# A change to a kernel

A Trainium2 kernel in Tile. Each change is traced through the code before it is run; then its result is given, and at the end why.

## The reference

~~~python
import numpy as np
import jax
import jax.numpy as jnp
def _softmax(x, axis=-1):
    return jax.nn.softmax(x, axis=axis)
def _gelu(x):
    return jax.nn.gelu(x, approximate=True)
def _silu(x):
    return jax.nn.silu(x)
def _sigmoid(x):
    return jax.nn.sigmoid(x)
def _layernorm(x, axis=-1, eps=1e-5):
    m = jnp.mean(x, axis=axis, keepdims=True)
    v = jnp.var(x, axis=axis, keepdims=True)
    return (x - m) / jnp.sqrt(v + eps)
def _scatter_add(tgt, idx, src, axis=0):
    return tgt.at[idx].add(src)
def _segment_sum(src, seg, n):
    return jax.ops.segment_sum(src, seg, n)
kernel_name = 'mk_gnn_resnorm_d1_gnn_768_125b85'
def setup_inputs(seed: int = 0):
    np.random.seed(seed)
    _w = jnp.asarray
    def _rec_inputs():
        import jax
        import jax.numpy as jnp
        _gk = jax.random.key(seed)
        x = -0.000364 + 1 * jax.random.normal(jax.random.fold_in(_gk, 1), (10000, 768), jnp.float32)
        _s = jax.random.randint(jax.random.fold_in(_gk, 2), (80000,), 0, 10000, jnp.int32)
        _d = jax.random.randint(jax.random.fold_in(_gk, 3), (80000,), 0, 10000, jnp.int32)
        _loop = jnp.arange(10000, dtype=jnp.int32)
        src = jnp.concatenate([_s, _d, _loop])
        dst = jnp.concatenate([_d, _s, _loop])
        _o = jnp.argsort(dst, stable=True)
        src = src[_o]
        dst = dst[_o]
        return x, src, dst
    x, src, dst = _rec_inputs()
    def _L0_gnn_setup():
        import jax, jax.numpy as jnp
        import numpy as np
        N_NODES = 20000
        N_EDGES = 160000
        IN_DIM = 768
        HID = 256
        HEADS = 4
        OUT_DIM = 768
        LN_EPS = 1e-05
        def _add_self_loops(edge_index, n):
            loop = jnp.arange(n, dtype=edge_index.dtype)
            return jnp.concatenate([edge_index, jnp.stack([loop, loop])], axis=1)
        def gat_conv(x, edge_index, W, a_src, a_dst, bias, heads, out_ch, concat):
            n = x.shape[0]
            ei = _add_self_loops(edge_index, n)
            src, dst = (ei[0], ei[1])
            xl = (x @ W).reshape(n, heads, out_ch)
            alpha_src = jnp.einsum('nhc,hc->nh', xl, a_src)
            alpha_dst = jnp.einsum('nhc,hc->nh', xl, a_dst)
            e = jax.nn.leaky_relu(alpha_src[src] + alpha_dst[dst], 0.2)
            m = jax.ops.segment_max(e, dst, num_segments=n)
            e = jnp.exp(e - m[dst])
            s = jax.ops.segment_sum(e, dst, num_segments=n)
            alpha = e / (s[dst] + 1e-16)
            msg = xl[src] * alpha[:, :, None]
            out = jax.ops.segment_sum(msg, dst, num_segments=n)
            out = out.reshape(n, heads * out_ch) if concat else out.mean(axis=1)
            return out + bias
        def layer_norm(x, g, b):
            mu = jnp.mean(x, axis=-1, keepdims=True)
            var = jnp.var(x, axis=-1, keepdims=True)
            return (x - mu) * jax.lax.rsqrt(var + LN_EPS) * g + b
        key = jax.random.key(seed)
        ks = jax.random.split(key, 16)
        s = 0.02
        HC = HID * HEADS
        return {'x': jax.random.normal(ks[0], (N_NODES, IN_DIM), jnp.float32), 'edge_index': jax.random.randint(ks[1], (2, N_EDGES), 0, N_NODES, jnp.int64 if jax.config.jax_enable_x64 else jnp.int32), 'W1': jax.random.normal(ks[2], (IN_DIM, HC), jnp.float32) * s, 'a_src1': jax.random.normal(ks[3], (HEADS, HID), jnp.float32) * s, 'a_dst1': jax.random.normal(ks[4], (HEADS, HID), jnp.float32) * s, 'b1': jnp.zeros((HC,), jnp.float32), 'g1': jnp.ones((HC,), jnp.float32), 'be1': jnp.zeros((HC,), jnp.float32), 'Wr1': jax.random.normal(ks[5], (IN_DIM, HC), jnp.float32) * s, 'br1': jnp.zeros((HC,), jnp.float32), 'W2': jax.random.normal(ks[6], (HC, OUT_DIM), jnp.float32) * s, 'a_src2': jax.random.normal(ks[7], (1, OUT_DIM), jnp.float32) * s, 'a_dst2': jax.random.normal(ks[8], (1, OUT_DIM), jnp.float32) * s, 'b2': jnp.zeros((OUT_DIM,), jnp.float32), 'g2': jnp.ones((OUT_DIM,), jnp.float32), 'be2': jnp.zeros((OUT_DIM,), jnp.float32), 'Wr2': jax.random.normal(ks[9], (HC, OUT_DIM), jnp.float32) * s, 'br2': jnp.zeros((OUT_DIM,), jnp.float32)}
    _L0_gnn_all = _L0_gnn_setup()
    _L0_gnn_in = {k: v for k, v in _L0_gnn_all.items() if k in ('W1', 'a_src1', 'a_dst1', 'b1', 'g1', 'be1', 'Wr1', 'br1', 'W2', 'a_src2', 'a_dst2', 'b2', 'g2', 'be2', 'Wr2', 'br2', )}
    del _L0_gnn_all
    return {
        "x": x,
        "src": src,
        "dst": dst,
        "L0_gnn_W1": _L0_gnn_in["W1"],
        "L0_gnn_a_src1": _L0_gnn_in["a_src1"],
        "L0_gnn_a_dst1": _L0_gnn_in["a_dst1"],
        "L0_gnn_b1": _L0_gnn_in["b1"],
        "L0_gnn_g1": _L0_gnn_in["g1"],
        "L0_gnn_be1": _L0_gnn_in["be1"],
        "L0_gnn_Wr1": _L0_gnn_in["Wr1"],
        "L0_gnn_br1": _L0_gnn_in["br1"],
        "L0_gnn_W2": _L0_gnn_in["W2"],
        "L0_gnn_a_src2": _L0_gnn_in["a_src2"],
        "L0_gnn_a_dst2": _L0_gnn_in["a_dst2"],
        "L0_gnn_b2": _L0_gnn_in["b2"],
        "L0_gnn_g2": _L0_gnn_in["g2"],
        "L0_gnn_be2": _L0_gnn_in["be2"],
        "L0_gnn_Wr2": _L0_gnn_in["Wr2"],
        "L0_gnn_br2": _L0_gnn_in["br2"],
    }
def reference(x, src, dst, L0_gnn_W1, L0_gnn_a_src1, L0_gnn_a_dst1, L0_gnn_b1, L0_gnn_g1, L0_gnn_be1, L0_gnn_Wr1, L0_gnn_br1, L0_gnn_W2, L0_gnn_a_src2, L0_gnn_a_dst2, L0_gnn_b2, L0_gnn_g2, L0_gnn_be2, L0_gnn_Wr2, L0_gnn_br2):
    import jax
    import jax.numpy as jnp
    def _L0_gnn_ref(x, edge_index, W1, a_src1, a_dst1, b1, g1, be1, Wr1, br1, W2, a_src2, a_dst2, b2, g2, be2, Wr2, br2):
        import jax, jax.numpy as jnp
        import numpy as np
        N_NODES = 20000
        N_EDGES = 160000
        IN_DIM = 768
        HID = 256
        HEADS = 4
        OUT_DIM = 768
        LN_EPS = 1e-05
        def _add_self_loops(edge_index, n):
            loop = jnp.arange(n, dtype=edge_index.dtype)
            return jnp.concatenate([edge_index, jnp.stack([loop, loop])], axis=1)
        def gat_conv(x, edge_index, W, a_src, a_dst, bias, heads, out_ch, concat):
            n = x.shape[0]
            ei = _add_self_loops(edge_index, n)
            src, dst = (ei[0], ei[1])
            xl = (x @ W).reshape(n, heads, out_ch)
            alpha_src = jnp.einsum('nhc,hc->nh', xl, a_src)
            alpha_dst = jnp.einsum('nhc,hc->nh', xl, a_dst)
            e = jax.nn.leaky_relu(alpha_src[src] + alpha_dst[dst], 0.2)
            m = jax.ops.segment_max(e, dst, num_segments=n)
            e = jnp.exp(e - m[dst])
            s = jax.ops.segment_sum(e, dst, num_segments=n)
            alpha = e / (s[dst] + 1e-16)
            msg = xl[src] * alpha[:, :, None]
            out = jax.ops.segment_sum(msg, dst, num_segments=n)
            out = out.reshape(n, heads * out_ch) if concat else out.mean(axis=1)
            return out + bias
        def layer_norm(x, g, b):
            mu = jnp.mean(x, axis=-1, keepdims=True)
            var = jnp.var(x, axis=-1, keepdims=True)
            return (x - mu) * jax.lax.rsqrt(var + LN_EPS) * g + b
        h0 = x
        h = gat_conv(x, edge_index, W1, a_src1, a_dst1, b1, HEADS, HID, True)
        h = layer_norm(h, g1, be1)
        h = jax.nn.relu(h)
        h = h + (h0 @ Wr1 + br1)
        h1 = h
        h = gat_conv(h, edge_index, W2, a_src2, a_dst2, b2, 1, OUT_DIM, False)
        h = layer_norm(h, g2, be2)
        h = h + (h1 @ Wr2 + br2)
        return h
    edge_index = jnp.stack([src, dst])
    x = _layernorm(x + _L0_gnn_ref(x, edge_index, L0_gnn_W1, L0_gnn_a_src1, L0_gnn_a_dst1, L0_gnn_b1, L0_gnn_g1, L0_gnn_be1, L0_gnn_Wr1, L0_gnn_br1, L0_gnn_W2, L0_gnn_a_src2, L0_gnn_a_dst2, L0_gnn_b2, L0_gnn_g2, L0_gnn_be2, L0_gnn_Wr2, L0_gnn_br2), axis=-1)
    return x
~~~

## The kernel

This version passes the check below. Parts that the changes do not touch are left out, as marked.

~~~python
import itertools
import math
from contextlib import ExitStack, contextmanager
import concourse.bass as bass
import concourse.tile as tile
from concourse import mybir
from concourse._compat import with_exitstack
from concourse.bass import ds
from concourse.masks import make_identity
F32 = mybir.dt.float32
I32 = mybir.dt.int32
BF16 = mybir.dt.bfloat16
AF = mybir.ActivationFunctionType
OP = mybir.AluOpType
AX = mybir.AxisListType
P = 128
BANK = 512
# ... lines 18 to 25 left out
G = 4
RING1 = 29
RING2 = 41
LEAD = 3
QUAD = 32
# ... lines 31 to 50 left out
def gnn_kernel(ctx, tc, x, x_cols, src, dst, src_col, dst_col, W1, a_src1, a_dst1, b1, g1, be1, Wr1, br1,
# ... lines 52 to 56 left out
    C1, C2 = H1 * DH1, H2 * DH2
    R1, R2 = C1 + 2 * H1 + 1, C2 + 2 * H2
    NT = -(-N // P)
    NP = NT * P
    NCH = src_col.shape[1]
    NA = dst.shape[0] // (P * P)
    CAPS = slot_counts(N, n_edges)
    SLOTS = CAPS
    TURNS = list(range(NT - 1, -1, -2))
    TURNS += sorted(set(range(NT)) - set(TURNS))
    FIRST, TOTAL = [0] * NT, 0
    for t in TURNS:
        FIRST[t], TOTAL = TOTAL, TOTAL + SLOTS[t]
    WAVES = [(n - 1) // G for n in SLOTS]
    SINGLE = sum(n - G * w for n, w in zip(SLOTS, WAVES))
    COLUMN, ALONE, WAVE = [0] * TOTAL, [0] * NT, [0] * NT
    a = w = 0
    for t in TURNS:
        ALONE[t], WAVE[t], u = a, w, SLOTS[t] - G * WAVES[t]
# ... lines 76 to 78 left out
    PSUM = bass.MemoryType.PSUM
    K0, K1 = D0 // P, C1 // P
# ... lines 81 to 88 left out
    consts = ctx.enter_context(tc.tile_pool(name="consts", bufs=1))
    ps_big = ps_tr = None
    @contextmanager
    def psum_for_products():
        nonlocal ps_big, ps_tr
        with tc.tile_pool(name="ps_big", bufs=2, space=PSUM) as ps_big, \
                tc.tile_pool(name="ps_tr", bufs=2, space=PSUM) as ps_tr:
            yield
    ident = consts.tile([P, P], F32, name="ident")
# ... lines 98 to 103 left out
    slots = consts.tile([P, TOTAL], I32, name="slots")
    order = consts.tile([P, NT], I32, name="order")
    loops = consts.tile([P, NT], F32, name="loops")
    fits = consts.tile([1, 1], I32, name="fits")
    lift = consts.tile([P, 1], F32, name="lift")
# ... lines 109 to 131 left out
        p = (pool or ps_big).tile([P, 2 * BANK], F32, name="big")
# ... lines 133 to 158 left out
    def prepare():
        with tc.tile_pool(name="prep", bufs=1, side="right") as pool, \
                tc.tile_pool(name="prep2", bufs=2, side="right") as pool2:
# ... lines 162 to 175 left out
            last = pool.tile([P, NA], F32, name="last")
# ... lines 177 to 183 left out
            NB = NT + 1
# ... lines 185 to 189 left out
            at = pool.tile([P, NB], I32, name="at")
# ... lines 191 to 232 left out
            before = pool.tile([P, NT + 1, D], BF16, name="before")
# ... lines 234 to 276 left out
            for j in range(0, NT, W):
# ... lines 278 to 282 left out
                nc.vector.tensor_tensor(place[:, :m], p[:, :m * D].rearrange("p (m d) -> p m d", d=D),
                                        base[:, None, :].to_broadcast([P, m, D]), op=OP.add)
                nc.vector.tensor_mul(place[:, :m], place[:, :m], hot[:, j:j + m, :])
                nc.vector.reduce_sum(rank[:, j:j + m], place[:, :m], axis=AX.X)
                nc.vector.tensor_copy(to[:, j:j + m], rank[:, j:j + m])
                if j // W % 2:
                    write(known)
                    known = j + m
                    yield
            while written < NT:
                write(NT)
                yield
            yield
            sorted_ = pool.tile([P, NT, 4], I32, name="sorted_")
            others = [pool.tile([P, NT, 4], I32, name=n) for n in ("rows", "nxt", "info")]
            with nc.allow_non_contiguous_dma(reason="16 bytes a node"):
                for to, d in zip([sorted_] + others, order_d):
                    nc.sync.dma_start(to, d.rearrange("(t p) f -> p t f", p=P))
                    yield
                nc.vector.tensor_scalar(less_rank, rank, -1.0, None, op0=OP.mult)
                nc.sync.dma_start(table1[:NP, R1 - 1:].rearrange("(p j) r -> p (j r)", p=P), less_rank)
                yield
# ... lines 305 to 316 left out
            def listed(t, window):
# ... lines 318 to 320 left out
                have, got, eq = (pool2.tile(shape, F32, name=n, bufs=1)[:, :m, :k] for n in ("have", "got", "eq"))
                nc.vector.tensor_tensor(have, node[:, None, :k].to_broadcast(v),
                                        filled[:, t:t + m, None].to_broadcast(v), op=OP.is_lt)
                nc.vector.tensor_tensor(eq, window, named[:, t:t + m, None].to_broadcast(v), op=OP.is_equal)
                nc.vector.tensor_mul(eq, eq, have)
                nc.vector.tensor_mul(eq, eq, far[:, None, :k].to_broadcast(v))
                nc.vector.tensor_reduce(loop[:, t:t + m], eq, axis=AX.X, op=OP.min)
                nc.vector.scalar_tensor_tensor(got, window, float(-NP), have, op0=OP.add, op1=OP.mult)
                nc.vector.tensor_tensor(have, far[:, None, :k].to_broadcast(v),
                                        loop[:, t:t + m, None].to_broadcast(v), op=OP.is_ge)
# ... lines 331 to 333 left out
                for i in range(m):
                    f = FIRST[t + i]
                    for c, d, q in runs(f + 1, f + SLOTS[t + i]):
                        nc.vector.tensor_scalar_add(slots[:, c:d], got[:, i, q - f - 1:q - f - 1 + d - c],
                                                    float(NP))
                    c = COLUMN[f]
                    nc.vector.tensor_copy(slots[:, c:c + 1], order[:, t + i:t + i + 1])
            asked = []
            for t in range(0, NT, LISTS):
                m, k = min(LISTS, NT - t), max(CAPS[t], 2)
                window = pool2.tile([P, LISTS, CAPS[0]], I32, name="window", bufs=3)[:, :m, :k]
                for i in range(m):
                    nc.gpsimd.indirect_dma_start(
                        out=window[:, i, :], out_offset=None, in_=src,
                        in_offset=bass.IndirectOffsetOnAxis(ap=begin[:, t + i:t + i + 1], axis=0))
# ... lines 349 to 351 left out
                yield
            yield
            for r in asked:
                listed(*r)
            nc.vector.tensor_scalar(loop, loop, 0.0, None, op0=OP.is_lt)
            nc.vector.tensor_scalar_add(loops, loop, 1.0)
            room = pool.tile([P, NT], F32, name="room")
            t = 0
            while t < NT:
                u = next((u for u in range(t, NT) if CAPS[u] != CAPS[t]), NT)
                nc.vector.memset(room[:, t:u], float(CAPS[t] - 1))
                t = u
            nc.vector.tensor_add(room, room, loop)
            nc.vector.tensor_sub(room, filled, room)
            nc.vector.reduce_max(wrong[:, 2:3], room, axis=AX.X)
            worst = pool.tile([P, 1], F32, name="worst")
            nc.vector.reduce_max(worst, wrong, axis=AX.X)
            yield
            p = ps_tr.tile([P, BANK // P, P], F32, name="tr")
            nc.tensor.transpose(p[:, 0, :], worst.to_broadcast([P, P]), ident)
            nc.vector.reduce_max(wrong[:, 0:1], p[:, 0, :], axis=AX.X)
            nc.vector.tensor_scalar(fits, wrong[0:1, 0:1], 0.0, None, op0=OP.is_le)
    def gather(to, table, index, **more):
        nc.gpsimd.indirect_dma_start(out=to, out_offset=None, in_=table,
                                     in_offset=bass.IndirectOffsetOnAxis(ap=index, axis=0), **more)
    def divided(small, h_, acc, total, bias, heads, dh):
        inv = small.tile([P, heads], F32, name="inv")
        nc.vector.tensor_scalar(inv, total, 1e-16, None, op0=OP.add)
        nc.vector.reciprocal(inv, inv)
        for h in range(heads):
            s = slice(h * dh, (h + 1) * dh)
            if bias is None:
                nc.vector.tensor_scalar(h_[:, s], acc[:, s], inv[:, h:h + 1], None, op0=OP.mult)
            else:
                nc.vector.scalar_tensor_tensor(h_[:, s], acc[:, s], inv[:, h:h + 1], bias[:, s],
                                               op0=OP.mult, op1=OP.add)
    class Ring:
        def __init__(self, pool, table, row, size, own, index, more=0):
# ... lines 390 to 397 stand in the diff
                elif q < self.size or self.own:
                    gather(self.slot(q)[:, :self.row], self.table[:, :], self.index(q))
                else:
                    gather(self.slot(q)[:, :self.row], self.table[:, :], self.index(q), bounds_check=NP - 1,
                           oob_is_err=False)
                self.issued = q + 1
        def slot(self, q):
            return self.rows[:, q % self.size, :]
        def parts(self, lo, hi):
            while lo < hi:
                r = lo % self.size
                m = min(hi - lo, self.size - r)
                yield lo, lo + m, self.rows[:, r:r + m, :]
                lo += m
    def logits(small, ring, lo, hi, ad, heads, c, top=None):
        n = hi - lo
        e = small.tile([P, ring.size, heads], F32, name="e")[:, :n]
        for a, b, rows in ring.parts(lo, hi):
            nc.vector.tensor_tensor(e[:, a - lo:b - lo], rows[:, :, c + heads:c + 2 * heads],
                                    ad[:, None, :].to_broadcast([P, b - a, heads]), op=OP.add)
        leaky(e, e)
        new = small.tile([P, heads], F32, name="new")
        nc.vector.reduce_max(new, e.rearrange("p k h -> p h k"), axis=AX.X)
        if top is not None:
            nc.vector.tensor_max(new, new, top)
        nc.vector.tensor_tensor(e, e, new[:, None, :].to_broadcast([P, n, heads]), op=OP.subtract)
        nc.scalar.activation(e, e, AF.Exp)
        for a, b, rows in ring.parts(lo, hi):
            for i, j, q in runs(a, b):
                nc.vector.tensor_scalar(slots[:, i:j], rows[:, q - a:q - a + j - i, R1 - 1], -1.0, float(NP),
                                        op0=OP.mult, op1=OP.min)
            nc.vector.memset(rows[:, :, c + heads:], -BIG)
        return e, new
    def normalised(small, e, heads, t):
        doubled(e, t)
        total = small.tile([P, heads], F32, name="total")
        nc.vector.reduce_sum(total, e.rearrange("p k h -> p h k"), axis=AX.X)
        nc.vector.tensor_scalar(total, total, 1e-16, None, op0=OP.add)
        nc.vector.reciprocal(total, total)
        nc.vector.tensor_mul(e, e, total[:, None, :].to_broadcast([P, e.shape[1], heads]))
    def doubled(e, t):
        nc.vector.tensor_scalar(e[:, 0], e[:, 0], loops[:, TURNS[t]:TURNS[t] + 1], None, op0=OP.mult)
    def multiply(row, e, dh):
        for h in range(e.shape[1]):
            s = slice(h * dh, (h + 1) * dh)
            nc.scalar.activation(row[:, s], row[:, s], AF.Copy, scale=e[:, h:h + 1])
    def weigh(acc, row, e, dh, shared=False):
        if shared:
            c = e.shape[1] * dh
            nc.vector.tensor_add(acc[:, :c], acc[:, :c], row[:, :c])
            return
        for h in range(e.shape[1]):
            s = slice(h * dh, (h + 1) * dh)
            nc.vector.scalar_tensor_tensor(acc[:, s], row[:, s], e[:, h:h + 1], acc[:, s],
                                           op0=OP.mult, op1=OP.add)
    def attend_parts(small, ring, acc, h_, ad, bias, heads, dh, t, summed):
        c = heads * dh
        groups = -(-SLOTS[t] * 2 // ring.size)
        cuts = [FIRST[t] + SLOTS[t] * g // groups for g in range(groups + 1)]
        top = total = None
        nc.vector.memset(acc[:, :c], 0.0)
        for lo, hi in zip(cuts, cuts[1:]):
            e, new = logits(small, ring, lo, hi, ad, heads, c, top)
            if lo == FIRST[t]:
                doubled(e, t)
            part = small.tile([P, heads], F32, name="part")
            nc.vector.reduce_sum(part, e.rearrange("p k h -> p h k"), axis=AX.X)
            if top is not None:
                fade = small.tile([P, heads], F32, name="fade")
                nc.vector.tensor_sub(fade, top, new)
                nc.scalar.activation(fade, fade, AF.Exp)
                for h in range(heads):
                    s = slice(h * dh, (h + 1) * dh)
                    nc.vector.tensor_scalar(acc[:, s], acc[:, s], fade[:, h:h + 1], None, op0=OP.mult)
                nc.vector.tensor_mul(fade, total, fade)
                nc.vector.tensor_add(part, part, fade)
            top, total = new, part
            sums, m = summed(lo, e)
            for q in range(lo + m, hi):
                shared = q >= lo + m + (hi - lo - m) // 3
                if shared:
                    multiply(ring.slot(q), e[:, q - lo], dh)
                weigh(acc, ring.slot(q), e[:, q - lo], dh, shared=shared)
            nc.vector.tensor_add(acc[:, :c], acc[:, :c], sums[:, :c])
            ring.fetch(hi + ring.size)
# ... lines 483 to 485 left out
    def deviation(small, parts):
        st = small.tile([P, len(parts), 6], F32, name="st")
        for j, a in enumerate(parts):
# ... lines 489 to 494 left out
    def scaled(to, parts, mean_and_deviation, g, b):
        mean, inv = mean_and_deviation
        c = 0
        for a in parts:
            d = c + a.shape[1]
            nc.vector.scalar_tensor_tensor(to[:, c:d], a, mean, g[:, c:d], op0=OP.subtract, op1=OP.mult)
            c = d
        nc.vector.reciprocal(inv, inv)
        nc.vector.scalar_tensor_tensor(to, to, inv, b, op0=OP.mult, op1=OP.add)
# ... lines 504 to 511 left out
    with tc.tile_pool(name="w1", bufs=1) as w1p, tc.tile_pool(name="l1", bufs=2) as io, \
# ... lines 513 to 531 left out
        def weight_steps():
# ... lines 533 to 548 left out
            row = io.tile([P, R1], F32, name="row")
# ... lines 550 to 552 left out
        steps = itertools.zip_longest(prepare(), weight_steps())
        for t in range(NT):
            p = product(xTs.pop(t), w1, C1)
            row = io.tile([P, R1], F32, name="row")
# ... lines 557 to 568 left out
        for _ in steps:
            pass
    SLOTS, FIRST, WAVES, ALONE, WAVE = ([v[t] for t in TURNS] for v in (SLOTS, FIRST, WAVES, ALONE, WAVE))
    def nodes(t):
        return order[:, TURNS[t]:TURNS[t] + 1]
    def ordered_layer1():
        with tc.tile_pool(name="b1", bufs=1) as pool, tc.tile_pool(name="small1", bufs=2) as small, \
                tc.tile_pool(name="ps_acc1", bufs=2, space=PSUM) as ps_acc, \
                tc.tile_pool(name="ps_h1", bufs=2, space=PSUM) as ps_half, \
                tc.tile_pool(name="ps_r1", bufs=1, space=PSUM) as ps_r, tc.manual_schedule():
            ring = Ring(pool, table1, R1, RING1, {}, lambda q: slots[:, COLUMN[q]:COLUMN[q] + 1])
            def fetch_x(t):
                xt = pool.tile([P, D0], F32, name="xt")
# ... lines 582 to 597 left out
            xt = fetch_x(0)
# ... lines 599 to 602 left out
            def summed(acc, diagonals, e, q, lo, hi, m):
                for k in range(lo, hi):
                    for i in range(H1):
                        nc.scalar.activation(diagonals[:, k * H1 + i, :], ident, AF.Copy,
                                             scale=e[:, k, i:i + 1])
                for k in range(lo, hi):
                    for i in range(H1):
                        c, d = i * DH1, (i + 1) * DH1
                        nc.tensor.matmul(acc[:, c:d], diagonals[:, k * H1 + i, :], ring.slot(q + k)[:, c:d],
                                         start=(k == 0 and c % BANK == 0),
                                         stop=(k == m - 1 and (d % BANK == 0 or d == C1)),
                                         skip_group_check=True)
            def weights_of(t):
                n, m = SLOTS[t], on_pe(t)
                e, _ = logits(small, ring, FIRST[t], FIRST[t] + n, ring.slot(FIRST[t])[:, C1:C1 + H1], H1, C1)
                yield e
                normalised(small, e, H1, t)
                acc = ps_acc.tile([P, 2 * BANK], F32, name="acc")
# ... lines 621 to 626 left out
            last = None
# ... lines 628 to 630 left out
            def store(t):
                nonlocal full
                row = pool.tile([P, R2], F32, name="row")
# ... lines 634 to 636 left out
                nc.sync.dma_start(table2[TURNS[t] * P:(TURNS[t] + 1) * P, :], row)
# ... lines 638 to 641 left out
            for t in range(NT + 1):
                live, events = t < NT, []
                n = SLOTS[t] if live else 0
                first = done = on_pe(t) if live else 0
                whole = live and n <= ring.size
# ... lines 647 to 649 left out
                def multiplied(upto):
                    nonlocal done
                    while whole and done < min(upto, n):
                        if shared(t, done):
                            multiply(ring.slot(FIRST[t] + done), e[:, done], DH1)
# ... lines 655 to 657 left out
                if last:
                    r_before, means = last
                    stats = deviation(small, pieces(means[:, :C1], BANK))
                for _ in ahead:
                    pass
                if full is not None:
# ... lines 664 to 668 left out
                if last:
                    h = pool.tile([P, C1], F32, name="h")
                    scaled(h, [means[:, :C1]], stats, g1_b, be1_b)
                    nc.vector.scalar_tensor_tensor(h, h, 0.0, r_before[:, :C1], op0=OP.max, op1=OP.add)
# ... lines 673 to 675 left out
                if last:
                    hT = pool.tile([P, K1, P], F32, name="hT")
                    events = [(first + j, move) for j, move in enumerate(halves(hT, h))]
                if live and t:
                    r = product(xT, wr1, C1, ps_r)
                def to_layer2():
                    nonlocal full
                    nc.sync.dma_start(h1_d[t - 1], hT.rearrange("p k n -> p (k n)"))
                    full = []
                    for c in range(0, R2, BANK):
                        q = ps_half.tile([P, BANK], F32, name="half")[:, :min(BANK, R2 - c)]
                        for j in range(K1):
                            nc.tensor.matmul(q, hT[:, j, :], w2[:, j, c:c + q.shape[1]],
                                             start=(j == 0), stop=(j == K1 - 1))
                        full.append((c, q))
                if last:
                    events.append((first + 2, to_layer2))
                def next_x():
                    nonlocal xt
                    xt = fetch_x(t + 1)
                if t + 1 < NT:
                    events.append((first + 2, next_x))
                def due(k):
                    while events and events[0][0] <= k:
                        events.pop(0)[1]()
                if live and not whole:
                    due(n)
                    sums, acc = (ps_acc.tile([P, 2 * BANK], F32, name="acc") for _ in range(2))
                    ad = small.tile([P, H1], F32, name="ad")
                    nc.vector.tensor_copy(ad, ring.slot(FIRST[t])[:, C1:C1 + H1])
                    def some(q, e):
                        m = min(ON_PE1, e.shape[1])
                        diagonals = pool.tile([P, ON_PE1 * H1, P], F32, name="diagonals")
                        summed(sums, diagonals, e, q, 0, m, m)
                        return sums, m
                    h = pool.tile([P, C1], F32, name="h")
                    attend_parts(small, ring, h, acc, ad, None, H1, DH1, t, some)
                ready = []
                ahead = iter(())
                if whole and t + 1 < NT and SLOTS[t + 1] + LEAD <= ring.size:
                    ahead = weights_of(t + 1)
                for k in range(n if whole else 0):
                    multiplied(k + 1 + LEAD)
                    if n - LEAD <= k < n - LEAD + 2:
                        ready += itertools.islice(ahead, 1)
                    if k >= first:
                        weigh(acc, ring.slot(FIRST[t] + k), e[:, k], DH1, shared=shared(t, k))
                    ring.fetch(FIRST[t] + k + 1 + ring.size)
                    due(k)
                due(DEGREES)
                ready += itertools.islice(ahead, max(2 - len(ready), 0))
                last = None
                if live:
                    last = r, acc
            store(NT - 1)
    def ordered_layer2():
        nonlocal ps_big
        with tc.tile_pool(name="b2", bufs=1) as pool, tc.tile_pool(name="small2", bufs=2) as small, \
                tc.tile_pool(name="ps_acc2", bufs=2, space=PSUM) as ps_acc, \
                tc.tile_pool(name="ps_q2", bufs=2, space=PSUM) as ps_big, tc.manual_schedule():
            wr2 = wr1.rearrange("p k n -> p (k n)")[:, :K1 * C2].rearrange("p (k n) -> p k n", n=C2)
            load(wr2, Wr2)
            parts = pieces(w2.rearrange("p k n -> p (k n)")[:, :6 * C1], C1)
            QUADS = [slice(g * QUAD, (g + 1) * QUAD) for g in range(G)]
            wide = pool.tile([P, (TOTAL - SINGLE) // G, G], I32, name="wide")
            narrow = slots[:, SINGLE:].rearrange("p (j s) -> p j s", s=G)
            for s, to in enumerate(QUADS):
                for g, come in enumerate(QUADS):
# ... lines 744 to 754 stand in the diff
            rest, flat = full, ring.rows.rearrange("p k n -> p (k n)")
            def at_end(n):
                nonlocal rest
                rest -= n
                return flat[:, rest:rest + n]
            brT = at_end(C1).rearrange("p (k n) -> p k n", n=P)
            nc.vector.tensor_copy(brT, br1_c[:, :, None].to_broadcast([P, K1, P]))
            firsts = [(at_end(C1), at_end(D0)) for _ in range(min(2, NT))][::-1]
            whole = rest // (R2 + 1)
            assert SLOTS[0] <= whole and NT > 1
            nc.vector.memset(ring.rows[:, :whole, R2], 1.0)
            def fetch_x(t):
                hT, xt = firsts[t] if t < 2 else (parts[t % 2], parts[2 + t % 2][:, :D0])
                nc.sync.dma_start(hT, h1_d[t])
                nc.sync.dma_start(xt, x_d[t])
                return hT.rearrange("p (k n) -> p k n", n=P), xt
            ins = {0: fetch_x(0)}
            ring.fetch(whole)
            adds = [parts[4][:, :C2], parts[5][:, :C2]]
            for to, v in zip(adds, (shift, br2)):
                nc.sync.dma_start(to, bass.AP(tensor=v.tensor, offset=v.offset, ap=[[0, P], [1, C2]]))
            b2_b = spread(pool, b2, "b2", nc.sync)
            ins[1] = fetch_x(1)
            g2_b, be2_b = (spread(pool, v, n, nc.sync) for v, n in ((g2, "g2"), (be2, "be2")))
            nc.vector.tensor_add(b2_b, b2_b, adds[0])
            nc.vector.tensor_add(be2_b, be2_b, adds[1])
            number = pool.tile([P, 1], F32, name="number")
            nc.gpsimd.iota(number, pattern=[[0, 1]], base=0, channel_multiplier=1,
                           allow_small_or_imprecise_dtypes=True)
            quad = pool.tile([P, G], F32, name="quad")
            mask = pool.tile([P, QUAD], F32, name="mask")
            for g, s in enumerate(QUADS):
                nc.vector.tensor_scalar(mask[s], node[s, s], number[s], None, op0=OP.is_equal)
            nc.vector.memset(quad, 0.0)
            for g, s in enumerate(QUADS):
# ... lines 790 to 806 stand in the diff
                    z = QUADS[0]
                    nc.vector.reduce_max(top[z, 0], f[z, :, :G].rearrange("p s g -> p g s"), axis=AX.X)
                    nc.vector.tensor_max(top[z, 0], top[z, 0], f[z, :, G])
                    nc.vector.tensor_add(top[z, 0], top[z, 0], f[z, :, G + 1])
                    nc.vector.tensor_copy(top[z, 1], f[z, :, G + 1])
                    leaky(top[z, 0], top[z, 0])
                    for s in QUADS[1:]:
# ... lines 814 to 876 stand in the diff
                nc.vector.tensor_add(h, h, r[:, :C2])
                mean, inv = deviation(small, pieces(h, C2 // 2))
                yield
                nc.vector.reciprocal(inv, inv)
                less = small.tile([P, 1], F32, name="less")
                nc.vector.scalar_tensor_tensor(less, mean, -1.0, inv, op0=OP.mult, op1=OP.mult)
                nc.scalar.activation(h, h, AF.Identity, bias=less, scale=inv)
                nc.gpsimd.indirect_dma_start(
# ... lines 885 to 910 stand in the diff
        def scaled_norm(small, a, n, g, b):
            mean, inv = inverse_deviation(small, a, n)
            nc.vector.scalar_tensor_tensor(a, a, mean, g, op0=OP.subtract, op1=OP.mult)
            nc.vector.scalar_tensor_tensor(a, a, inv, b, op0=OP.mult, op1=OP.add)
        def plain_norm(small, a, n):
            mean, inv = inverse_deviation(small, a, n)
            nc.vector.tensor_scalar(a, a, mean, inv, op0=OP.subtract, op1=OP.mult)
        def after_layer1(work, small, acc, total, xt, wr1, w2, wr2, vec):
            b1_b, g1_b, be1_b, br1_b = vec
            h = work.tile([P, C1], F32, name="h")
            r = product(transposed(work, xt, D0, "xT"), wr1, C1)
            rb = work.tile([P, C1], F32, name="rb")
            nc.vector.tensor_add(rb, r[:, :C1], br1_b)
            divided(small, h, acc, total, b1_b, H1, DH1)
            scaled_norm(small, h, C1, g1_b, be1_b)
            nc.vector.scalar_tensor_tensor(h, h, 0.0, rb, op0=OP.max, op1=OP.add)
            hT = transposed(work, h, C1, "hT")
            q = product(hT, w2, R2)
            row = work.tile([P, R2], F32, name="row")
            nc.scalar.copy(row, q[:, :R2])
            q = product(hT, wr2, C2)
            nc.vector.tensor_add(xt, q[:, :C2], xt)
            return row, xt
        def after_layer2(keep, small, acc, total, r2, vec):
            b2_b, g2_b, be2_b = vec
            h = keep.tile([P, C2], F32, name="h")
            divided(small, h, acc, total, b2_b, H2, DH2)
            scaled_norm(small, h, C2, g2_b, be2_b)
            nc.vector.tensor_add(h, h, r2)
            plain_norm(small, h, C2)
            return h
        def layer2_vectors(pool):
            b2_b, g2_b, be2_b, br2_b = (spread(pool, v, n) for v, n in
                                        ((b2, "b2"), (g2, "g2"), (be2, "be2"), (br2, "br2")))
            nc.vector.tensor_add(be2_b, be2_b, br2_b)
            return b2_b, g2_b, be2_b
        def rows_of(t):
            return min(P, N - t * P)
        def find_bounds(bounds):
            with tc.tile_pool(name="find", bufs=1) as pool:
# ... lines 951 to 954 left out
                nc.vector.tensor_reduce(ends[:, 0], rows, axis=AX.X, op=OP.min)
                nc.vector.tensor_reduce(ends[:, 1], rows, axis=AX.X, op=OP.max)
                least, most = (pool.tile([P, NA, P], F32, name=n) for n in ("least", "most"))
                for i, to in enumerate((least, most)):
                    for a in range(NA):
                        p = ps_tr.tile([P, BANK // P, P], F32, name="tr")
                        nc.tensor.transpose(p[:, 0, :], ends[:, i, a:a + 1].to_broadcast([P, P]), ident)
# ... lines 962 to 969 left out
                nc.vector.scalar_tensor_tensor(hit, least.rearrange("p a e -> p (a e)"), span[:, 1:2], hit,
                                               op0=OP.is_le, op1=OP.mult)
                at = pool.tile([P, NA * P], F32, name="at")
                got = pool.tile([P, 2], F32, name="got")
                for i, (step, base) in enumerate(((-1, NA * P), (1, 1))):
                    nc.gpsimd.iota(at, pattern=[[step, NA * P]], base=base, channel_multiplier=0,
                                   allow_small_or_imprecise_dtypes=True)
                    nc.vector.tensor_mul(at, at, hit)
                    nc.vector.reduce_max(got[:, i:i + 1], at, axis=AX.X)
                nc.vector.tensor_scalar(got[:, 0:1], got[:, 0:1], -1.0, float(NA * P), op0=OP.mult, op1=OP.add)
                nc.vector.tensor_tensor(got[:, 0:1], got[:, 0:1], got[:, 1:2], op=OP.min)
                nc.vector.tensor_copy(bounds, got)
        def attend_chunks(keep, work, small, lists, table, row, heads, dh, t):
            srcs, dsts, bounds = lists
            c = heads * dh
            zg = BANK // P // heads
            acc = keep.tile([P, row], F32, name="gacc")
            nc.sync.dma_start(acc, table[t * P:(t + 1) * P, :])
            top = keep.tile([P, heads], F32, name="top")
            nc.vector.tensor_copy(top, acc[:, c + heads:c + 2 * heads])
# ... lines 990 to 994 left out
            nc.vector.tensor_add(tmp, top, adm[:, :heads])
# ... lines 996 to 1000 left out
            with tc.For_i(lo, hi, G) as i:
                idx = small.tile([P, G], I32, name="idx")
                nc.vector.tensor_copy(idx, srcs[:, ds(i, G)])
                own = small.tile([P, G], F32, name="own")
                nc.vector.tensor_scalar(own, dsts[:, ds(i, G)], float(-t * P), None, op0=OP.add)
                xg = work.tile([P, G, row], F32, name="gx")
# ... lines 1007 to 1009 left out
                nc.vector.tensor_tensor(hot, node[:, None, :].to_broadcast([P, G, P]),
                                        own[:, :, None].to_broadcast([P, G, P]), op=OP.is_equal)
                off = work.tile([P, G, P], F32, name="off")
                nc.gpsimd.tensor_scalar(off, hot, BIG, -BIG, op0=OP.mult, op1=OP.add)
                hotT = work.tile([P, G, P], F32, name="hotT")
                ph = ps_tr.tile([P, BANK // P, P], F32, name="tr")
# ... lines 1016 to 1051 left out
                agg = ps_big.tile([P, 2 * BANK], F32, name="big")
                for g in range(G):
                    nc.tensor.matmul(tot, hot[:, g, :], e[:, g, :], start=(g == 0), stop=(g == G - 1))
                for g in range(G):
# ... lines 1056 to 1058 left out
                    for h in range(heads):
                        for k in range(h * dh, (h + 1) * dh, BANK):
                            ke = min((h + 1) * dh, k + BANK)
                            nc.tensor.matmul(agg[:, k:ke], wt[:, h, :], xg[:, g, k:ke],
                                             start=(g == 0 and k % BANK == 0),
                                             stop=(g == G - 1 and (ke % BANK == 0 or ke == c)),
                                             skip_group_check=True)
# ... lines 1066 to 1072 left out
        with ExitStack() as s:
            s.enter_context(psum_for_products())
            lp = s.enter_context(tc.tile_pool(name="lists", bufs=1))
# ... lines 1076 to 1080 left out
            wr2 = weights(lp, Wr2, "wr2")
# ... lines 1082 to 1084 left out
            with tc.tile_pool(name="gkeep", bufs=1) as keep, tc.tile_pool(name="gwork", bufs=1) as work, \
                    tc.tile_pool(name="gsmall", bufs=1) as small:
                for t in range(NT):
                    xt = keep.tile([P, D0], F32, name="xt")
# ... lines 1089 to 1093 left out
                    row, r2 = after_layer1(work, small, acc, total, xt, wr1, w2, wr2, vec1)
                    nc.sync.dma_start(table2[t * P:(t + 1) * P, :], row)
                    nc.sync.dma_start(res2[t * P:(t + 1) * P, :], r2)
            with tc.tile_pool(name="gv2", bufs=1) as vp, tc.tile_pool(name="gkeep2", bufs=1) as keep, \
                    tc.tile_pool(name="gwork2", bufs=1) as work, tc.tile_pool(name="gsmall2", bufs=1) as small:
# ... lines 1099 to 1151 left out
~~~

## The check

Each version is built for the chip and then run in the instruction-level simulator with its race detector on. The run must end, and the outputs must be finite and agree with the reference within bounds. A version can fail by a data race, a semaphore race, a deadlock, NaN or inf, wrong values, a read of memory that it has not written, or a refusal by the build. The simulator fills memory that was never written with NaN and refuses most reads of bytes that still belong to an earlier tile. Tile gives a tile its slot at its first write; tiles of one tag take their slots in the order in which the code first writes them, while other ready work may be reordered; a deadlock over slots is found when the kernel is built.

## Change 1, to the kernel above

~~~diff
--- before.py
+++ after.py
@@ -390,8 +390,12 @@
             self.table, self.size, self.own, self.issued, self.index = table, size, own, 0, index
             self.row = row
             self.rows = pool.tile([P, size, row + more], F32, name="ring")
+            if own:
+                self.idle = pool.tile([P, BANK], F32, name="idle")
         def fetch(self, upto):
             for q in range(self.issued, min(upto, TOTAL)):
+                if self.own and q % 6 == 0:
+                    nc.gpsimd.memset(self.idle, 0.0)
                 if q in self.own:
                     nc.sync.dma_start(self.slot(q)[:, :self.row],
                                       self.table[self.own[q] * P:(self.own[q] + 1) * P, :])
@@ -744,11 +748,12 @@
                     nc.vector.tensor_copy(wide[to, :, g], narrow[come, :, s])
             own, at = {}, {}
             for t in range(NT):
-                own[FIRST[t] + G * WAVES[t]] = TURNS[t]
+                own[FIRST[t]] = TURNS[t]
+                u = SLOTS[t] - G * WAVES[t]
                 for k in range(SLOTS[t]):
-                    j, g = WAVE[t] + k // G, k % G
-                    c = ALONE[t] + k - G * WAVES[t]
-                    at[FIRST[t] + k] = (wide[:, j, g:g + 1] if k < G * WAVES[t] else slots[:, c:c + 1])
+                    j, g = WAVE[t] + (k - u) // G, (k - u) % G
+                    c = ALONE[t] + k
+                    at[FIRST[t] + k] = slots[:, c:c + 1] if k < u else wide[:, j, g:g + 1]
             ring = Ring(pool, table2, R2, RING2, own, at.get, more=1)
             assert max(SLOTS) <= RING2 and G * QUAD == P
             full = RING2 * (R2 + 1)
@@ -790,17 +795,19 @@
                 nc.vector.memset(quad[s, g:g + 1], 1.0)
             def exponents(t):
                 n, w = SLOTS[t], WAVES[t]
-                m = G * w
+                u = n - G * w
                 e = small.tile([P, RING2], F32, name="e")[:, :n]
                 for a, b, rows in ring.parts(FIRST[t], FIRST[t] + n):
                     nc.vector.tensor_copy(e[:, a - FIRST[t]:b - FIRST[t]], rows[:, :, C2 + 1])
                 F = G + 2
                 f = small.tile([P, G, F], F32, name="f")
-                nc.vector.tensor_add(f[:, 0, G + 1:], ring.slot(FIRST[t] + m)[:, C2:C2 + 1], lift)
-                nc.vector.reduce_max(f[:, 0, G:G + 1], e[:, m:], axis=AX.X)
-                top = small.tile([P, 2, G], F32, name="top")
+                ad = f[:, 0, G + 1:]
+                nc.vector.tensor_add(ad, ring.slot(FIRST[t])[:, C2:C2 + 1], lift)
+                nc.vector.reduce_max(f[:, 0, G:G + 1], e[:, :u], axis=AX.X)
+                peak = small.tile([P, 1], F32, name="peak")
                 if w:
-                    waves = e[:, :m].rearrange("p (j g) -> p j g", g=G)
+                    top = small.tile([P, 2, G], F32, name="top")
+                    waves = e[:, u:].rearrange("p (j g) -> p j g", g=G)
                     nc.vector.reduce_max(f[:, 0, :G], waves.rearrange("p j g -> p g j"), axis=AX.X)
                     for g in range(1, G):
                         nc.vector.tensor_copy(f[QUADS[0], g, :], f[QUADS[g], 0, :])
@@ -814,63 +821,65 @@
                         nc.vector.tensor_copy(top[s], top[z])
                     mine = small.tile([P, G], F32, name="mine")
                     nc.vector.tensor_mul(mine, top[:, 0], quad)
-                    peak = small.tile([P, 1], F32, name="peak")
                     nc.vector.reduce_sum(peak, mine, axis=AX.X)
                     nc.vector.tensor_tensor(waves, waves, top[:, None, 1, :].to_broadcast([P, w, G]), op=OP.add)
                 else:
-                    peak = small.tile([P, 1], F32, name="peak")
-                    nc.vector.tensor_add(peak, f[:, 0, G:G + 1], f[:, 0, G + 1:])
+                    nc.vector.tensor_add(peak, f[:, 0, G:G + 1], ad)
                     leaky(peak, peak)
-                nc.vector.tensor_scalar(e[:, m:], e[:, m:], f[:, 0, G + 1:], None, op0=OP.add)
+                nc.vector.tensor_scalar(e[:, :u], e[:, :u], ad, None, op0=OP.add)
                 leaky(e, e)
                 if w:
                     nc.vector.tensor_tensor(waves, waves, top[:, None, 0, :].to_broadcast([P, w, G]),
                                             op=OP.subtract)
-                nc.vector.tensor_scalar(e[:, m:], e[:, m:], peak, None, op0=OP.subtract)
+                nc.vector.tensor_scalar(e[:, :u], e[:, :u], peak, None, op0=OP.subtract)
                 nc.scalar.activation(e, e, AF.Exp)
                 return e
-            def summed(t, e):
-                m = G * WAVES[t]
-                nc.vector.tensor_scalar(e[:, m:m + 1], e[:, m:m + 1], loops[:, TURNS[t]:TURNS[t] + 1], None,
-                                        op0=OP.mult)
-                acc = ps_acc.tile([P, 2 * BANK], F32, name="acc")
-                if not m:
-                    return acc
-                spots = pool.tile([P, G * (RING2 // G), QUAD], F32, name="spots", bufs=2)[:, :m]
-                nc.vector.tensor_tensor(spots, mask[:, None, :].to_broadcast([P, m, QUAD]),
-                                        e[:, :m, None].to_broadcast([P, m, QUAD]), op=OP.mult)
-                for k in range(0, m, G):
+            def weighed(t, e):
+                n, w = SLOTS[t], WAVES[t]
+                u = n - G * w
+                spots = None
+                if w:
+                    spots = pool.tile([P, G * (RING2 // G), QUAD], F32, name="spots", bufs=2)[:, :n - u]
+                    nc.vector.tensor_tensor(spots, mask[:, None, :].to_broadcast([P, n - u, QUAD]),
+                                            e[:, u:, None].to_broadcast([P, n - u, QUAD]), op=OP.mult)
+                nc.vector.tensor_scalar(e[:, :1], e[:, :1], loops[:, TURNS[t]:TURNS[t] + 1], None, op0=OP.mult)
+                h = parts[4 + t % 2][:, :R2 + 1]
+                for k in range(u):
+                    row = ring.slot(FIRST[t] + k)
+                    if k:
+                        nc.vector.scalar_tensor_tensor(h, row, e[:, k:k + 1], h, op0=OP.mult, op1=OP.add)
+                    else:
+                        nc.vector.tensor_scalar(h, row, e[:, :1], None, op0=OP.mult)
+                return spots
+            def summed(t, spots, acc):
+                w = WAVES[t]
+                q = FIRST[t] + SLOTS[t] - G * w
+                for j in range(w):
                     for c in range(0, R2 + 1, BANK):
                         d = min(R2 + 1, c + BANK)
                         for g, s in enumerate(QUADS):
-                            nc.tensor.matmul(acc[s, c:d], spots[:, k + g, :],
-                                             ring.slot(FIRST[t] + k + g)[:, c:d],
-                                             start=(k == 0), stop=(k == m - G), skip_group_check=True)
-                return acc
-            def singles(t, e, acc):
-                c, m = R2 + 1, G * WAVES[t]
-                for k in range(m, SLOTS[t]):
-                    row = ring.slot(FIRST[t] + k)[:, :c]
-                    if k:
-                        nc.vector.scalar_tensor_tensor(acc[:, :c], row, e[:, k:k + 1], acc[:, :c],
-                                                       op0=OP.mult, op1=OP.add)
-                    else:
-                        nc.vector.tensor_scalar(acc[:, :c], row, e[:, :1], None, op0=OP.mult)
-            def residual(t):
+                            nc.tensor.matmul(acc[s, c:d], spots[:, G * j + g, :], ring.slot(q + G * j + g)[:, c:d],
+                                             start=(j == 0), stop=(j == w - 1), skip_group_check=True)
+                    yield
+            def residual(t, r):
                 hT, xt = ins.pop(t)
-                r = ps_big.tile([P, 2 * BANK], F32, name="big")
                 for c in range(0, C2, BANK):
                     d = min(C2, c + BANK)
-                    nc.tensor.matmul(r[:, c:d], ident, xt[:, c:d], start=True, stop=False)
+                    nc.tensor.matmul(r[:, c:d], ident, xt[:, c:d], start=True, stop=False, skip_group_check=True)
                     for j in range(K1):
-                        nc.tensor.matmul(r[:, c:d], hT[:, j, :], wr2[:, j, c:d], start=False, stop=(j == K1 - 1))
-                return r
+                        nc.tensor.matmul(r[:, c:d], hT[:, j, :], wr2[:, j, c:d], start=False, stop=(j == K1 - 1),
+                                         skip_group_check=True)
+                        if j % 2:
+                            yield
             def norms(t, acc, r):
-                h = parts[4 + t % 2][:, :C2]
+                whole_h = parts[4 + t % 2]
+                h = whole_h[:, :C2]
+                if acc is not None:
+                    nc.vector.tensor_add(whole_h[:, :R2 + 1], whole_h[:, :R2 + 1], acc[:, :R2 + 1])
                 inv = small.tile([P, 1], F32, name="inv")
-                nc.vector.tensor_scalar(inv, acc[:, R2:R2 + 1], 1e-16, None, op0=OP.add)
+                nc.vector.tensor_scalar(inv, whole_h[:, R2:R2 + 1], 1e-16, None, op0=OP.add)
                 nc.vector.reciprocal(inv, inv)
-                nc.vector.scalar_tensor_tensor(h, acc[:, :C2], inv, b2_b, op0=OP.mult, op1=OP.add)
+                nc.vector.scalar_tensor_tensor(h, h, inv, b2_b, op0=OP.mult, op1=OP.add)
                 stats = deviation(small, pieces(h, C2 // 2))
                 yield
                 scaled(h, [h], stats, g2_b, be2_b)
@@ -885,26 +894,41 @@
                     out=out, out_offset=bass.IndirectOffsetOnAxis(ap=nodes(t), axis=0),
                     in_=h, in_offset=None, bounds_check=N - 1, oob_is_err=False)
                 yield
+            def residual_of(t):
+                r = ps_big.tile([P, 2 * BANK], F32, name="big")
+                return r, residual(t, r)
             q = product(brT, wr2, C2)
-            rs = {0: residual(0)}
+            r, steps = residual_of(0)
+            for _ in steps:
+                pass
             last = iter(())
             for t in range(NT):
                 e = exponents(t)
                 next(last, None)
-                acc = summed(t, e)
+                spots = weighed(t, e)
+                ring.fetch(FIRST[t] + SLOTS[t] - G * WAVES[t] + RING2)
                 next(last, None)
                 if not t:
                     nc.vector.tensor_add(be2_b, be2_b, q[:, :C2])
+                acc = ps_acc.tile([P, 2 * BANK], F32, name="acc") if WAVES[t] else None
+                sums = summed(t, spots, acc) if WAVES[t] else iter(())
+                steps = iter(())
                 if t + 1 < NT:
-                    rs[t + 1] = residual(t + 1)
+                    r_next, steps = residual_of(t + 1)
+                next(sums, None)
+                for _ in sums:
+                    next(steps, None)
+                    next(steps, None)
+                for _ in steps:
+                    pass
                 if not t:
                     nc.vector.memset(ring.rows[:, whole:, R2], 1.0)
-                singles(t, e, acc)
                 next(last, None)
                 ring.fetch(FIRST[t] + SLOTS[t] + RING2)
                 if t + 2 < NT:
                     ins[t + 2] = fetch_x(t + 2)
-                last = norms(t, acc, rs.pop(t))
+                last = norms(t, acc, r)
+                r = r_next
             for _ in last:
                 pass
     def general_path():
~~~

### Trace

1. The hunks in order:
   - `Ring.__init__` adds the tile `idle`, `[P, BANK]` F32, only when `own` is non-empty. `fetch` adds a gpsimd memset of it at each q divisible by 6.
   - `own` and `at`: the self row moves from index `G*WAVES[t]` to index 0. The u single rows come first and the waves after.
   - `exponents`: slices become `:u` and `u:`, `ad` is a view, `peak` is allocated up front, and `top` only if w.
   - `summed` and `singles` become `weighed` (VectorE into `parts[4 + t % 2]`, 771 columns) and a generator `summed` (PE into PSUM `acc`).
   - `residual` becomes a generator that takes `r`.
   - `norms` adds `acc` to `whole_h`.
   - The main loop gains an early `ring.fetch(FIRST[t] + SLOTS[t] - G * WAVES[t] + RING2)`. The residual of t+1 now follows it, interleaved with the sums.

2. `idle`: who reads it? Nobody. GpSimd may memset SBUF, and the dependency tracking orders its successive writes. Layer 1 passes `{}`, so it gets no tile. Layer 2 grows by 2048 bytes per partition. The pool total cannot be formed from the printed lines, so it carries no finding.

3. Index map. Take SLOTS = 30: WAVES = 29//4 = 7, u = 2. Before: k = 0..27 from `wide`, k = 28, 29 from `slots[ALONE+0]`, `[ALONE+1]`, with the own row at k = 28. After: k = 0, 1 give ALONE+0 and ALONE+1, and k = 2..29 give j = WAVE+0..6, g = 0..3. The same index set is used and the own row is at ALONE+0 again. With SLOTS = 4, WAVES = 0 and u = 4: all alone. The permutation agrees in `exponents` (`e[:, u:]` has 4w columns), in `weighed` (loops at column 0) and in `summed` (`q + G*j + g` against `spots[:, G*j + g]`).

4. `exponents` without waves: `top` is read only under `if w`. `peak` is written in either branch before `e[:, :u] - peak`. `f[:, 0, G + 1:]` is written before `ad` is read. Closed.

5. `weighed`: `h = parts[4 + t % 2][:, :R2 + 1]` is 771 wide and each part has C1 = 1024 columns. k = 0 writes h with `tensor_scalar`, and u is at least 1, so later reads see written bytes. Are `adds` still needed there at t = 0? Both `tensor_add` calls into `b2_b` and `be2_b` precede it in code. For t = 2, part 4 was last used by norms(0). Its third `next`, in trip 1, traces the final stage and its output DMA, so the t = 2 write comes after that DMA in code. Column R2 of a ring row is 1.0, so `whole_h[:, R2]` holds the sum of the weights.

6. PSUM: `acc[s, c:d]` with start at j = 0 per quadrant and bank. Columns 0..511 are one bank and 512..770 the next. The Trainium skill's PSUM page gives the zero region as bank times the written quadrants. Each quadrant is one group, so g does not clear its neighbours. Interleaved `r` matmuls go to another tile, hence another bank. VectorE reads `acc` with one PSUM input plus SBUF, which is legal. `acc` is None exactly when WAVES is 0, and `norms` tests that.

7. `ps_big` with two slots: q, r(0), then r(1). The read of q into `be2_b` is traced before `residual_of(1)` writes. r(2) takes the slot of r(0), whose reader in norms(0) stage 2 is traced by the first `next(last)` of trip 1, before r(2). No slot cycle appears.

8. Early fetch, steady state. At trip t it issues q up to FIRST+u+40, whose slots are those of FIRST..FIRST+u-1. These singles were read by `exponents` and `weighed`, both traced already. Wave rows lie beyond and are fetched after `summed`. Closed for t ≥ 1.

9. Early fetch at t = 0. What else lives in the ring then? `flat` has full = 41*771 = 31611 columns. `at_end(C1)` gives brT 30587..31611. The list comprehension gives first the pair hT 29563..30587, xt 28795..29563, then the pair hT 27771..28795, xt 27003..27771. `[::-1]` makes `firsts[0]` the lower pair and `firsts[1]` the upper pair. rest = 27003 and whole = 27003//771 = 35, so slots 0..34 are plain ring rows.
   - `ring.fetch(whole)` leaves issued = 35.
   - `ins[1] = fetch_x(1)` loads `firsts[1]`, columns 28795..30587.

10. Does anything read `firsts[1]` before the ring takes its columns? Readers: `residual(1)` only. In trip 0 the order is `exponents(0)`, `weighed(0)`, then `ring.fetch(0 + u + 41)`, then `acc`, then `residual_of(1)` and its steps. FIRST[0] is 0, since FIRST is reordered by TURNS. The early fetch therefore issues q = 35..40+u, and u is 1 to 4.
    - q = 37 writes slot 37, columns 28527..29297, covering the start of xt(1).
    - q = 38 writes 29298..30068, the rest of xt(1) and part of hT(1).
    - q = 39 writes 30069..30839, the rest of hT(1).

    Only column R2 of each slot is spared.

11. Does a guard delay it? `fetch` has only `min(upto, TOTAL)`. `residual` is a generator whose first instruction, even `ins.pop`, runs at the first `next(steps)`, after the early fetch. Formerly `rs[t + 1] = residual(t + 1)` stood before the only fetch of the trip. The dependency tracking follows code order: the gathers wait for the `fetch_x(1)` writes, and the matmuls of residual(1) wait for the gathers. So no race results; the matmuls read table2 rows deterministically as hT and xt. Those bytes are written, so no unwritten read occurs either.

12. brT and `firsts[0]` are safe: `product(brT, ...)` and all steps of residual(0) are traced before the loop. The memset of `ring.rows[:, whole:, R2]` comes after residual(1), so it does no extra harm, and it precedes tile 1's weighing.

13. Consequence: r for tile 1 is x plus h1 @ Wr2 made from unrelated gathered rows. It is added to h before the last normalisation, so 128 nodes get unrelated output rows. Real table2 rows are finite. A padding row could bring `-BIG` into hT, and the definition of BIG is left out, so an overflow is possible but not shown.

14. Weighing: indices, PSUM groups and slot turns close. The overwrite of `firsts[1]` by q = 37..39 is certain on every schedule, and its expected form is finite wrong values. An overflow from padding is the lesser possibility, and space for `idle` a small one.

Verdict before the run: it gives wrong values (chance of passing: 4 in 100).

### Result

The version produced NaN or inf.

~~~text
NonfiniteError: st_24133 has 68 nonfinite elements, 4.427083333333334%
~~~

## Trying a fix

Step 10 finds it: the early `ring.fetch` overwrites `firsts[1]`. The 68 elements at 4.427 % mean 1536 in `st_24133`, one `[P, 2, 6]` statistics tile, likely taken after adding the corrupted `r`. Step 13's `-BIG` likely overflows there. Trip 0 must fetch only after `residual(1)`; its late fetch suffices.

~~~diff
--- before.py
+++ after.py
@@ -907,5 +907,6 @@
                 next(last, None)
                 spots = weighed(t, e)
-                ring.fetch(FIRST[t] + SLOTS[t] - G * WAVES[t] + RING2)
+                if t:
+                    ring.fetch(FIRST[t] + SLOTS[t] - G * WAVES[t] + RING2)
                 next(last, None)
                 if not t:
~~~

In trip 0 `issued` now stays at 35 until every step of `residual(1)` has been traced, so `hT` and `xt` of tile 1 are intact when the matmuls read them. The later fetch asks for a higher bound and supplies all skipped rows. From trip 1 on the early fetch reuses only weighed singles. No tile or byte is added. A second fault behind the early stop, such as a race at the reordered sums, remains the main risk. Chance of passing: 88 in 100.

The patched version passed the check.

The pass confirms that trip 0's early refill was the fault, and the guard cures it; the patched version was not run on a chip. `-BIG` as the source of the overflow is unproven, since BIG's definition and the lines that fill the padding row of `table2` are left out. Only trip 0's early refill is given up. "asks for a higher bound" holds only where `WAVES[0]` is above 0; at 0 the two bounds are equal. No other printed place needs the guard.

## Why change 1 failed

Columns parked in the ring's tail may be refilled only after their last reader stands in the code, because accesses are ordered as they are written. Before the change, `rs[t + 1] = residual(t + 1)` stood ahead of the trip's only `ring.fetch`, which protected `firsts[1]`. The patched trip 0 has that order again. By the code's order a chip would read the same overwritten operands and give wrong rows for tile 1 (not run).

The trace in hindsight. Steps 9 to 11 reach the real fault. Step 13 went wrong in its weighing: it took "Real table2 rows are finite" as the main case and left padding as "possible but not shown". Step 14 carried that into its forecast of finite wrong values. Finite inputs do not settle it, because `mean, inv = deviation(small, pieces(h, C2 // 2))` takes a deviation over what residual(1) adds. That it squares those values is inferred, since most of its body is left out. In layer 2 `self.own` is not empty, so `fetch` gathers each of q = 37 to 39 that is not a tile's own row by the branch without `bounds_check`, padding indices included. Layer 1's `nc.vector.memset(rows[:, :, c + heads:], -BIG)` hinted at the size used for masked logits. Placing columns C2 and C2+1 of slots 37 and 38 inside `xt` and `hT` would have made NaN or inf the better forecast, though BIG's size and the contents of the padding row of `table2` stay unprinted.

Step 13 also named only hT as the way in; slot 37 puts its two logits directly into `xt` columns 500 and 501, which the identity matmul adds to `r`. Step 7 credits the first `next(last)` of trip 1 with reading r(0). That call stops at the first `yield`, and the second one reads r(0), still before `residual_of(2)`. Its conclusion holds.

To carry over. When a refill of a ring moves ahead of work whose inputs are parked in the ring's unused tail, map the new rows column by column onto those inputs. Then follow mask-sized values into any squaring step before calling the result finite.
